# A change to a kernel

A Trainium2 kernel in raw Bass. Each change is traced through the code before it is run; then its result is given, and at the end why.

## The inputs

From the reference program:

~~~python
kernel_name = 'mk_adaln_d1_jaxref_r8_bc00a9'
~~~

The reference program's inputs, by name, type and shape:

~~~text
L0_attn_hidden_states: float32 [8, 512, 128]
L0_attn_Wq: float32 [128, 128]
L0_attn_bq: float32 [128]
L0_attn_Wk: float32 [128, 128]
L0_attn_bk: float32 [128]
L0_attn_Wv: float32 [128, 128]
L0_attn_bv: float32 [128]
L0_attn_Wo: float32 [128, 128]
L0_attn_bo: float32 [128]
L0_attn_rel_emb: float32 [257, 8]
L0_attn_M: float32 [16, 8, 8]
L0_attn_z: float32 [16, 8]
L0_attn_gate_alpha: float32 []
L0_ffn_gate_w: float32 [32, 128]
L0_ffn_gate_bias: float32 [32]
L0_ffn_w_gate: float32 [32, 64, 128]
L0_ffn_w_up: float32 [32, 64, 128]
L0_ffn_w_down: float32 [32, 128, 64]
L0_ffn_sh_gate: float32 [128, 128]
L0_ffn_sh_up: float32 [128, 128]
L0_ffn_sh_down: float32 [128, 128]
L0_c: float32 [8, 128]
L0_wmod: float32 [128, 768]
~~~

## The kernel

This version passes the check below. Parts that the changes do not touch are left out, as marked.

~~~python
from contextlib import ExitStack
import numpy as np
import concourse.bass as bass
from concourse import mybir
F32 = mybir.dt.float32
BF16 = mybir.dt.bfloat16
F32R = mybir.dt.float32r
ALU = mybir.AluOpType
ACT = mybir.ActivationFunctionType
AX_X = mybir.AxisListType.X
P = 128
B, S, D = 8, 512, 128
H, HD = 16, 8
HP = H // 2
KB = S // P
QG = 32
NG = S // QG
MAX_REL = 128
SLOT = 64
PIECES = [(0, 0), (0, 1), (0, 2), (1, 0), (1, 1), (2, 0)]
MROW = HD * len(PIECES)
TW = 2 * S
E, I, G = 32, 64, 8
TOPG, TOPK = 4, 8
BLK = E * I // P
BIG = 3.0e38
SCORE_SCALE = float(1.0 / np.sqrt(np.float32(HD)))
NT = 3
NPAIR = 2
# ... lines 30 to 35 stand in the diff
NGATED = 3
NINNER = 3
# ... lines 38 to 43 stand in the diff
    ctx = ExitStack()
    with ctx:
        def sb(name, shape, dt=F32):
            return ctx.enter_context(nc.sbuf_tensor(name, shape, dt))
        def sem(name):
            return ctx.enter_context(nc.semaphore(name))
        ident = sb("ident", [P, P])
        identb = sb("identb", [P, P], BF16)
        wq, wk, wv, wo = (sb(n, [P, D]) for n in ("wq", "wk", "wv", "wo"))
        bq, bk = sb("bq", [P, 1]), sb("bk", [P, 1])
        bv, bo = sb("bv", [P, D]), sb("bo", [P, 1])
        mod_all = sb("mod_all", [P, 7, B])
        mod_mag = sb("mod_mag", [P, 2, B])
        mz = sb("mz", [P, D + H])
        gate, one_minus_gate = sb("gate", [P, 1]), sb("one_minus_gate", [P, 1])
# ... lines 59 to 74 left out
        x_pre = sb("x_pre", [P, KB, D])
        v_new = x_pre
        mod_pre = sb("mod_pre", [P, 2])
        stats = sb("stats", [P, KB, 6])
        mean_var = sb("mean_var", [P, KB, 2])
        rstd = sb("rstd", [P, KB])
        h_t = sb("h_t", [P, S])
        q_t, k_t = sb("q_t", [P, S]), sb("k_t", [P, S])
        rest = sb("rest", [P, S])
        q_pc, k_pc, far_pc = (sb(n, [P, 3, S], BF16) for n in ("q_pc", "k_pc", "far_pc"))
        q_even, q_odd = sb("q_even", [P, 3, S], BF16), sb("q_odd", [P, 3, S], BF16)
        q_lead = sb("q_lead", [P, HD, S // HD], BF16)
        sigma = sb("sigma", [P, S])
        linear = [sb(n, [P, KB, D]) for n in ("linear_even", "linear_odd")]
        linear_den = sb("linear_den", [P, KB, H])
# ... lines 90 to 97 stand in the diff
        qst = sb("qst", [P, 2, HP, S], BF16)
        qrel = sb("qrel", [P, H, S], BF16)
        probs = sb("probs", [P, 2, H, QU])
        spare = probs[:].rearrange("p a h q -> p (a h q)")
        ctx_t = spare[:, 0:4 * S].rearrange("p (a q) -> p a q", a=4)
        comb_t, attn_t, h2_t = ctx_t[:, 0, :], ctx_t[:, 1, :], ctx_t[:, 3, :]
        h2_nat = spare[:, 2 * S:3 * S].rearrange("p (n d) -> p n d", d=D)
        comb = spare[:, 4 * S:5 * S].rearrange("p (n d) -> p n d", d=D)
        x_res = spare[:, 5 * S:6 * S].rearrange("p (n d) -> p n d", d=D)
        gated = spare[:, 6 * S:9 * S].rearrange("p (a q) -> p a q", a=NGATED)
        silu_g = spare[:, 9 * S:11 * S].rearrange("p (a q) -> p a q", a=2)
        inner = spare[:, 11 * S:14 * S].rearrange("p (a q) -> p a q", a=NINNER)
        y_t = spare[:, 14 * S:15 * S]
        combine_t = sb("combine_t", [3 * E, S], BF16)
        h2_hi, h2_lo = sb("h2_hi", [P, S], F32R), sb("h2_lo", [P, S], F32R)
# ... lines 113 to 143 left out
        ps = ctx.enter_context(nc.psum_tensor("ps", [P, 8, 512], F32))
        bank = [ps[:, n, :] for n in range(8)]
        k_dram = nc.dram_tensor("k_pieces", [2, 3, D, S], BF16, kind="Internal").ap()
        q_dram = nc.dram_tensor("q_pieces", [3, 3, D, S], BF16, kind="Internal").ap()
        max_dram = nc.dram_tensor("max_rows_by_slot", [2, HP, S], BF16, kind="Internal").ap()
# ... lines 149 to 156 left out
        lead_copied, lead_stored, max_stored = sem("lead_copied"), sem("lead_stored"), sem("max_stored")
# ... lines 158 to 167 left out
        content_ready, rel_ready, scores_a, group_maxima, col_max_turned, max_rows_done, max_in = (
            sem(n) for n in ("content_ready", "rel_ready", "scores_a", "group_maxima", "col_max_turned", "max_rows_done", "max_in"))
# ... lines 170 to 177 left out
        logits_done, sigmoid_done, combine_done, combine_turned, combine_t_done = (
            sem(n) for n in ("logits_done", "sigmoid_done", "combine_done", "combine_turned", "combine_t_done"))
# ... lines 180 to 184 left out
        carried = [h_done, x2_done, q_copies_done, stacks_in, content_ready, rel_ready, scores_b, pieces_stored, scores_a,
                   col_max_turned, max_in, exps, pv_done, comb_done, sigma_done, h_turned, far_pieces_done,
                   stored, linear_halves, linear_mm, handed_over, lead_copied, lead_stored,
                   max_stored, inner_done]
# ... lines 189 to 195 left out
        unused = [slice(SLOT * s + MROW, SLOT * (s + 1)) for s in range(2)]
        fills = []
        for s, rows in enumerate(unused):
            own_slot = slice(SLOT * s, SLOT * (s + 1))
            fills += [(qst[own_slot, 1 - s].rearrange("p a q -> p (a q)").bitcast(F32), a["zeros"]),
                      (qst[rows, s].rearrange("p a q -> p (a q)").bitcast(F32), a["zeros"][0:SLOT - MROW])]
            fills += [(qrel[rows, HP * t:HP * (t + 1), :].rearrange("p h q -> p (h q)").bitcast(F32),
                       a["zeros"][0:SLOT - MROW]) for t in range(2)]
            fills += [(dst[rows].rearrange("p a q -> p (a q)").bitcast(F32), a["ones"]) for dst in (kst, kst_far)]
        table_loads = [
            (rel_lead32, a["rel_lead"]), (rel32, a["rel"]), (piece_mask[:], a["piece_mask"]), (wo[:], a["wo"]),
            (w_router[:], a["w_router"]),
            (b_router[:], a["b_router"].partition_broadcast(P)), (sel32[:], a["sel"]),
        ]
        expert_loads = [(wg32, a["wg"]), (wu32, a["wu"]), (wd[:], a["wd"])]
# ... lines 211 to 217 stand in the diff
        ACT_AT = dict(comb=5, attn=8, h2=20, route=23)
        DVE_AT = dict(comb=0, hand=2, residual=11, norm=16, route=26)
        TURN_C = 52
        LEADS = [0] + [2] * 16
# ... lines 222 to 228 stand in the diff
        VALUES = (1, 3, 5, 7)
        POOL_SETS, VEC_SETS = 3, 3
        block = ctx.enter_context(nc.Block())
        @block.sync
        def _(sp):
            def load(pairs, done):
                for dst, src in pairs:
                    sp.dma_start(dst, src).then_inc(done, 16)
            def load_x(b):
                sp.dma_start(x_pre[:], a["x"][bass.ds(b, 1)].rearrange("o (n p) d -> p (o n) d", p=P)
                             ).then_inc(x_in, 16)
            def load_for_output(b):
                sp.wait_ge(pv_done, ONE + NU * (b + 1))
                sp.nop(nofuse=True)
                sp.dma_start(x_res, a["x"][bass.ds(b, 1)].rearrange("o (n p) d -> p (o n) d", p=P)).then_inc(res_in, 16)
            def store_pieces(b, first=False):
                sp.wait_ge(stacks_in, ONE + 16 * N_STACK * b)
                sp.nop(nofuse=True)
# ... lines 247 to 253 left out
                sp.nop(nofuse=True)
                sp.wait_ge(rel_ready, ONE + N_OPS * b)
                sp.dma_start(lead[:].rearrange("p a j -> p (a j)"),
                             lead_dram.rearrange("i (r a) j -> r i (a j)", a=HP)).then_inc(lead_in, 16)
# ... lines 258 to 264 left out
            def load_stacks(b):
                sp.wait_ge(pieces_stored, ONE + 16 * N_STORES * (b + 1))
                sp.nop(nofuse=True)
                sp.wait_ge(scores_b, ONE + KB * NG * b)
                issued = 0
                def issue(dst, src):
                    nonlocal issued
                    sp.dma_start(dst, src).then_inc(stacks_in, 16)
                    issued += 1
                for s in range(2):
                    for r, (pq, _) in enumerate(PIECES):
                        rows = slice(SLOT * s + HD * r, SLOT * s + HD * (r + 1))
                        issue(qst[rows, s], q_dram[0, pq].rearrange("(s d a) q -> s d a q", d=HD, s=2)[s])
                    for r, n, pq, pk in RUNS:
                        rows = slice(SLOT * s + HD * r, SLOT * s + HD * (r + n))
                        for dst, keys in ((kst, k_dram[0]), (kst_far, k_dram[1])):
                            issue(dst[rows].rearrange("p a q -> p (a q)"),
                                  keys[pk:pk + n].rearrange("r (s d a) q -> s r d (a q)", d=HD, s=2)[s])
                        for t in range(2):
                            issue(qrel[rows, HP * t:HP * (t + 1), :].rearrange("p h q -> p (h q)"),
                                  q_dram[1 + s, pq].rearrange("(t d a) q -> t d (a q)", d=HD, t=2)[t].unsqueeze(
# ... lines 286 to 303 stand in the diff
                sp.dma_start(out[bass.ds(b, 1)].rearrange("o (n p) d -> p (o n) d", p=P), x_keep[:]).then_inc(stored, 16)
            load(mod_loads, mod_in)
            load_x(0)
            load(first_loads, first_in)
            load(table_loads, tables_in)
            load(fills, fills_in)
            store_pieces(0, first=True)
# ... lines 311 to 317 stand in the diff
                load_x(b + 1)
# ... lines 319 to 325 stand in the diff
                store_out(t - 1)
            load_for_output(B - 1)
            store_out(B - 2)
            store_out(B - 1)
            sp.wait_ge(stored, ONE + 16 * B)
        @block.gpsimd
        def _(pool):
            for s in carried:
                pool.sem_inc(s, ONE)
            pool.memset(minus_half[:], -0.5).then_inc(pool_set, 1)
            pool.memset(q_even[:], 0.0).then_inc(pool_set, 1)
            pool.memset(q_odd[:], 0.0).then_inc(pool_set, 1)
            def first_norm(b):
                pool.wait_ge(var_done, b + 1)
                pool.tensor_tensor(rstd[:], mean_var[:, :, 1], minus_half[:], ALU.pow).then_inc(rstd_done, 1)
            def query_copies(b):
                pool.wait_ge(q_pieces_done, b + 1)
                pool.nop(nofuse=True)
                pool.wait_ge(pieces_stored, ONE + 16 * N_STORES * b)
                pool.nop(nofuse=True)
                for parity, dst in enumerate((q_even, q_odd)):
                    pool.tensor_copy(dst[:, :, parity:S:2], q_pc[:, :, parity:S:2]).then_inc(q_copies_done, 1)
            def content_operands(b):
                pool.wait_ge(scores_a, ONE + NL * b)
                for part in range(N_OPS):
                    js = slice(part * S // HD // N_OPS, (part + 1) * S // HD // N_OPS)
                    pool.tensor_tensor(content_op[:, js],
                                       q_pc[:, 0, :].rearrange("p (j i) -> p j i", i=HD)[:, js].unsqueeze(2).broadcast_to(
                                           [P, S // HD // N_OPS, HP, HD]),
                                       ownb[:].unsqueeze(1).unsqueeze(3).broadcast_to([P, S // HD // N_OPS, HP, HD]),
                                       ALU.mult).then_inc(content_ready, 1)
            def rel_operands(b):
                pool.wait_ge(lead_in, 16 * (b + 1))
                for part in range(N_OPS):
                    js = slice(part * S // HD // N_OPS, (part + 1) * S // HD // N_OPS)
                    pool.tensor_tensor(rel_op[:, js],
                                       lead[:, :, js].rearrange("p a j -> p j a").unsqueeze(3).broadcast_to(
                                           [P, S // HD // N_OPS, HP, HD]),
                                       ownb[:].unsqueeze(1).unsqueeze(1).broadcast_to([P, S // HD // N_OPS, HP, HD]),
                                       ALU.mult).then_inc(rel_ready, 1)
            def weigh_block(f, n):
                pool.wait_ge(spread_copied, BLK * f + n + 1)
                pool.nop(nofuse=True)
                if n >= NINNER:
                    pool.wait_ge(down_mm, (BLK + 1) * f + n - NINNER + 1)
                    pool.nop(nofuse=True)
# ... lines 372 to 409 left out
        def _(act):
# ... lines 411 to 414 left out
            def turned_h(b):
                act.wait_ge(h_turned, ONE + b + 1)
                act.activation(h_t[:], bank[3], ACT.Identity, bias=mod_pre[:, 0:1],
                               scale=mod_pre[:, 1:2]).then_inc(h_t_done, 1)
            def bias_q(b):
                act.wait_ge(sigma_done, ONE + b)
                act.wait_ge(q_mm, b + 1)
                act.activation(q_t[:], bank[3], ACT.Identity, bias=bq[:]).then_inc(q_biased, 1)
            def bias_k(b):
                act.wait_ge(far_pieces_done, ONE + b)
                act.wait_ge(k_mm, b + 1)
                act.activation(k_t[:], bank[3], ACT.Identity, bias=bk[:]).then_inc(k_biased, 1)
            def copy_lead(b):
                act.wait_ge(q_pieces_done, b + 1)
                act.wait_ge(lead_stored, ONE + 16 * b)
                act.copy(q_lead[:], q_pc[:, 0, :].rearrange("p (j i) -> p i j", i=HD)).then_inc(lead_copied, 1)
            def exp_negative(b):
                act.wait_ge(neg_part_done, b + 1)
                act.activation(sigma[:], sigma[:], ACT.Exp).then_inc(neg_exp_done, 1)
            def copy_combine(b, at):
                act.wait_ge(combine_turned, b + 1)
# ... lines 436 to 442 stand in the diff
                    q0 = QG * (g % UNIT)
                    act.activation(probs[:, u % 2, :, q0:q0 + QG], bank[n % NT].rearrange("p (h q) -> p h q", q=QG),
                                   ACT.Exp, scale=SCORE_SCALE).then_inc(exps, 1)
                    if prepare_next and n == TURN_H:
                        turned_h(b + 1)
                    if prepare_next and n == MM_Q:
                        bias_q(b + 1)
                    if prepare_next and n == MM_K:
                        bias_k(b + 1)
                        copy_lead(b + 1)
                    if prepare_next and n == EXP_NEG:
                        exp_negative(b + 1)
                    if b > 0 and n == TURN_C:
                        copy_combine(b - 1, 3)
            def gate_block(f, n):
# ... lines 458 to 460 left out
                act.activation(silu_g[:, n % 2, :], bank[4], ACT.Silu).then_inc(silu_done, 1)
            def copy_spread(f, n):
# ... lines 463 to 465 left out
                act.copy(spread[:, n % NSPREAD, :], bank[TAIL_BANK]).then_inc(spread_copied, 1)
            def scale_output(f):
                act.wait_ge(kept, 2 * f + 1)
                act.wait_ge(down_mm, (BLK + 1) * (f + 1))
                act.activation(y_t, bank[7], ACT.Identity, scale=mod_y[:, 0:1]).then_inc(y_t_done, 1)
            def after_attend(b, feed, maxima_next):
                act.wait_ge(pv_done, ONE + NU * (b + 1))
                for c in range(2):
                    act.copy(ctx_t[:, c, :], bank[4 + c]).then_inc(ctx_copied_a, 1)
                def steps(h):
                    if h == ACT_AT["comb"]:
                        act.wait_ge(comb_turned, b + 1)
                        act.copy(comb_t, bank[TAIL_BANK]).then_inc(comb_t_done, 1)
                    if h == ACT_AT["attn"]:
                        act.wait_ge(attn_mm, b + 1)
                        act.activation(attn_t, bank[TAIL_BANK], ACT.Identity, bias=mod_post[:, 4:5],
                                       scale=mod_post[:, 0:1]).then_inc(attn_t_done, 1)
                    if h == ACT_AT["h2"]:
                        act.wait_ge(h2_turned, b + 1)
                        act.activation(h2_t, bank[TAIL_BANK], ACT.Identity, bias=mod_post[:, 1:2],
                                       scale=mod_post[:, 2:3]).then_inc(h2_t_done, 1)
                    if h == ACT_AT["route"]:
                        act.wait_ge(logits_done, b + 1)
                        act.activation(score[:], ps[:, TAIL_BANK, 0:KB * E].rearrange("p (n e) -> p n e", e=E),
                                       ACT.Sigmoid).then_inc(sigmoid_done, 1)
# ... lines 491 to 501 left out
                if not maxima_next:
                    copy_combine(b, TAIL_BANK)
# ... lines 504 to 526 left out
        def _(dve):
# ... lines 528 to 537 left out
            def modulation():
                scales, gates = mod_all[:, 1:5:3, :], mod_all[:, 2:6:3, :]
                dve.wait_ge(mod_mm, 1)
                const_link(dve.tensor_copy(mod_all[:, 0:6, :], ps[:, 0, 0:6 * B].rearrange("p (m b) -> p m b", b=B)))
# ... lines 542 to 559 left out
            def variance(link, src, ready):
# ... lines 561 to 563 left out
                dve.nop(nofuse=True)
# ... lines 565 to 575 left out
            def prepare(b, first=False, route_of=None):
# ... lines 577 to 592 left out
                if first:
                    dve.wait_ge(first_in, 16 * len(first_loads))
                    dve.tensor_copy(ownb[:], own[:]).then_inc(masks_ready, 1)
                    dve.tensor_copy(identb[:], ident[:]).then_inc(masks_ready, 1)
# ... lines 597 to 604 left out
                def split(src, pc, done):
                    link(dve.tensor_copy(pc[:, 0, :], src[:]))
                    link(dve.tensor_tensor(rest[:], src[:], pc[:, 0, :], ALU.subtract))
                    link(dve.tensor_copy(pc[:, 1, :], rest[:]))
                    dve.tensor_tensor(pc[:, 2, :], rest[:], pc[:, 1, :], ALU.subtract).then_inc(done, 1)
# ... lines 610 to 618 left out
                dve.wait_ge(scores_a, ONE + NL * b)
                dve.wait_ge(k_biased, b + 1)
                split(k_t, k_pc, k_pieces_done)
                for far in range(2):
                    half = slice(far * S // 2, (far + 1) * S // 2)
                    last = dve.tensor_scalar(k_t[:, half], k_t[:, half], rel_far[:, far:far + 1], None, ALU.add)
# ... lines 625 to 629 left out
                dve.tensor_tensor(v_new[:], bank[3].rearrange("p (n d) -> p n d", d=D),
# ... lines 631 to 633 left out
                for half in range(2):
                    dve.wait_ge(linear_mm, ONE + 2 * b + half + 1)
                    two = ps[:, 3, 0:2 * (D + H)].rearrange("p (n m) -> p n m", m=D + H)
                    den = linear_den[:, 2 * half:2 * half + 2, :]
                    link(dve.tensor_scalar(den, two[:, :, D:D + H], 1e-6, None, ALU.add))
                    link(dve.reciprocal(den, den))
                    link(dve.tensor_scalar(den, den, one_minus_gate[:], None, ALU.mult))
                    dve.tensor_tensor(
                        linear[b % 2][:, 2 * half:2 * half + 2, :].rearrange("p n (h d) -> p n h d", d=HD),
                        two[:, :, 0:D].rearrange("p n (h d) -> p n h d", d=HD),
                        den.unsqueeze(3).broadcast_to([P, 2, H, HD]), ALU.mult).then_inc(linear_halves, 1)
                if count != PREP_LINKS:
                    raise ValueError(f"PREP_LINKS is {count}")
            def hand_over(b):
                dve.wait_ge(v_new_done, b + 1)
                dve.wait_ge(pv_done, ONE + NU * b)
                dve.tensor_copy(v_ones[:, :, :, 0:HD].rearrange("p n h d -> p (n h) d"),
# ... lines 651 to 665 stand in the diff
                dve.wait_ge(silu_done, e + 1)
                dve.wait_ge(up_mm, e + 1)
                if n >= NGATED:
                    dve.wait_ge(inner_done, ONE + BLK * f + n - NGATED + 1)
                dve.tensor_tensor(gated[:, n % NGATED, :], bank[5], silu_g[:, n % 2, :],
                                  ALU.mult).then_inc(gated_done, 1)
            def add_output(f):
                dve.wait_ge(kept, 2 * f + 2)
                dve.wait_ge(y_turned, f + 1)
                dve.tensor_tensor(x_keep[:], bank[OUT_BANK].rearrange("p (n d) -> p n d", d=D), x_keep[:],
                                  ALU.add).then_inc(x2_done, 1)
            def split(b, feed):
                dve.wait_ge(h2_t_done, b + 1)
                if feed:
                    dve.wait_ge(up_mm, (BLK + 1) * b)
# ... lines 681 to 687 left out
            def route(b):
# ... lines 689 to 694 left out
                def rank_groups():
                    dve.wait_ge(sigmoid_done, b + 1)
# ... lines 697 to 707 left out
                    dve.nop(nofuse=True)
# ... lines 709 to 711 left out
                    dve.nop(nofuse=True)
# ... lines 713 to 715 left out
                def choose_experts():
# ... lines 717 to 721 left out
                    dve.nop(nofuse=True)
# ... lines 723 to 725 left out
                    dve.nop(nofuse=True)
# ... lines 727 to 730 left out
                def weigh_experts():
                    link(dve.tensor_tensor(weight[:], score[:], chosen[:], ALU.mult))
                    link(dve.tensor_reduce(weight_sum[:], weight[:], AX_X, ALU.add))
# ... lines 734 to 748 left out
            def after_attend(b, feed, maxima_next):
# ... lines 750 to 755 left out
                def combine_heads():
                    dve.wait_ge(linear_halves, ONE + 2 * (b + 1))
                    dve.wait_ge(ctx_turned, b + 1)
                    local = ps[:, 0:4, :].rearrange("p n (h m) -> p (n h) m", m=32)
# ... lines 760 to 764 left out
                def residual():
                    dve.wait_ge(res_in, 16 * (b + 1))
                    dve.wait_ge(attn_turned, b + 1)
                    dve.tensor_tensor(x1[:], bank[TAIL_BANK].rearrange("p (n d) -> p n d", d=D), x_res,
                                      ALU.add).then_inc(residual_done, 1)
                    dve.wait_ge(residual_done, b + 1)
                def steps(h):
                    if h == DVE_AT["comb"]:
                        combine_heads()
                    if maxima_next and h == DVE_AT["hand"]:
                        hand_over(b + 1)
                    if h == DVE_AT["residual"]:
                        residual()
                        variance(link, x1, var2_done)
                    if h == DVE_AT["norm"]:
                        dve.wait_ge(rstd2_done, b + 1)
                        normalise(x1, h2_nat, h2_done)
                    if not maxima_next and h == DVE_AT["route"]:
                        route(b)
                if feed:
                    dve.wait_ge(kept, 2 * b)
                batch_columns(mod_post, 2, 5, b)
                dve.wait_ge(pv_done, ONE + NU * (b + 1))
                for c in range(2, 4):
                    dve.tensor_copy(ctx_t[:, c, :], bank[4 + c]).then_inc(ctx_copied_v, 1)
# ... lines 790 to 800 stand in the diff
                    steps(3 * k + 2)
                split(b, feed)
                if feed:
                    add_output(b - 1)
                if count != OUT_LINKS:
                    raise ValueError(f"OUT_LINKS is {count}")
            def feed_last(f):
                for n in range(BLK + 1):
                    gate_block(f, n)
                add_output(f)
# ... lines 811 to 818 stand in the diff
                keep(t - 1)
                prepare(t + 1, route_of=t - 1)
                after_attend(t, True, True)
            keep(B - 2)
            route(B - 2)
            after_attend(B - 1, True, False)
            keep(B - 1)
            feed_last(B - 1)
        @block.tensor
        def _(pe):
            pe.wait_ge(silu_c_done, 1)
            for m in range(6):
                last = pe.matmul(ps[:, 0, B * m:B * (m + 1)], wmod[:, D * m:D * (m + 1)], silu_c, start=True, stop=True)
            last.then_inc(mod_mm, 1)
            def turn(dst, src, identity):
                for n in range(KB):
                    last = pe.transpose(dst(n), src(n), identity)
                return last
            def cut(tile, n):
# ... lines 838 to 843 stand in the diff
                pe.matmul(bank[3], w[:], h_t[:], start=True, stop=True).then_inc(done, 1)
            def project_v(b):
                pe.wait_ge(k_biased, b + 1)
                for n in range(KB):
                    last = pe.matmul(cut(bank[3], n), cut(h_t, n), wv[:], start=True, stop=True)
                last.then_inc(v_mm, 1)
            def linear_half(b, half):
                if half == 0:
                    pe.wait_ge(sigma_done, ONE + b + 1)
                    pe.nop(nofuse=True)
                    pe.wait_ge(v_new_done, b + 1)
                else:
                    pe.wait_ge(linear_halves, ONE + 2 * b + 1)
                for n in range(2):
                    last = pe.matmul(ps[:, 3, (D + H) * n:(D + H) * (n + 1)], cut(sigma, 2 * half + n), mz[:],
                                     start=True, stop=True)
                last.then_inc(linear_mm, 1)
            def lead_scores(b, us):
                for u in us:
                    if u % (NL // N_OPS) == 0:
                        part = u // (NL // N_OPS)
                        pe.wait_ge(content_ready, ONE + N_OPS * b + part + 1)
                        pe.nop(nofuse=True)
                        pe.wait_ge(rel_ready, ONE + N_OPS * b + part + 1)
                        pe.nop(nofuse=True)
                    if u == 0:
                        pe.wait_ge(exps, ONE + KB * NG * b)
                        pe.nop(nofuse=True)
                        pe.wait_ge(comb_done, ONE + b)
                        pe.nop(nofuse=True)
                    elif u == 1:
                        pe.wait_ge(linear_halves, ONE + 2 * (b + 1))
                        pe.nop(nofuse=True)
                    else:
                        pe.wait_ge(group_maxima, NL * b + u - NPAIR + 1)
                        pe.nop(nofuse=True)
                    pair = 2 * (u % NPAIR)
                    for s in range(2):
                        rows = slice(SLOT * s, SLOT * (s + 1))
                        pe.matmul(bank[pair + s],
                                  content_op[rows, 2 * u:2 * u + 2].rearrange("p c a i -> p (c a i)"),
                                  k_pc[rows, 0, :], start=True, stop=False, tile_position=(SLOT * s, 0),
                                  skip_group_check=True)
                for u in us:
                    pair = 2 * (u % NPAIR)
                    for c in range(2):
                        j = 2 * u + c
                        t0 = S - 1 - HD * j
                        for s in range(2):
                            rows = slice(SLOT * s, SLOT * (s + 1))
                            last = pe.matmul(ps[SLOT * c:SLOT * (c + 1), pair + s, :],
                                             rel_op[rows, j].rearrange("p a i -> p (a i)"),
# ... lines 896 to 908 stand in the diff
                keys = kst if near(kb, g) else kst_far
                for hp in range(HP):
                    last = pe.matmul(dst.rearrange("p (s a q) -> p a s q", s=2, a=HP)[:, hp], cut(keys[:, hp, :], kb),
                                     qst[:, :, hp, QG * g:QG * (g + 1)], start=(hp == 0),
                                     stop=(hp == HP - 1 and not near(kb, g)), skip_group_check=True)
                by_query = dst.rearrange("p (h q) -> p h q", q=QG)
                for j in range(0, QG if near(kb, g) else 0, 2):
                    q0 = QG * g + j
                    t0 = P * kb - q0 + S - 1
                    last = pe.matmul(by_query[:, :, j:j + 2], rel[:, t0:t0 + P], qrel[:, :, q0:q0 + 2],
# ... lines 919 to 925 stand in the diff
                    if fed is not None:
                        pe.wait_ge(x2_done, ONE + fed)
                        pe.nop(nofuse=True)
                pe.wait_ge(exps, ONE + KB * NG * b + UNIT * (u + 1))
                for c in quarters:
                    for j in range(4):
                        last = pe.matmul(ps[32 * j:32 * (j + 1), 4 + c, QU * half:QU * (half + 1)],
                                         v_ones[:, kb, 4 * c + j, :], probs[:, u % 2, 4 * c + j, :],
                                         start=(u == 0), stop=(kb == KB - 1), tile_position=(0, 32 * j),
                                         skip_group_check=True)
                if 3 in quarters:
                    last.then_inc(pv_done, 1)
            def turn_combine(b, at):
                pe.wait_ge(combine_done, b + 1)
                pe.nop(nofuse=True)
                turn(lambda n: bank[at].bitcast(BF16)[0:3 * E, P * n:P * (n + 1)],
                     lambda n: combine_pc[:, n, :, :].rearrange("p s e -> p (s e)"),
                     identb[:]).then_inc(combine_turned, 1)
# ... lines 944 to 951 stand in the diff
                    if prepare_next and n == TURN_H:
                        turn_h(b + 1)
                    if prepare_next and n == MM_Q:
                        project(b + 1, wq, h_t_done, q_mm)
                    if prepare_next and n == MM_K:
                        project(b + 1, wk, q_biased, k_mm)
                    if prepare_next and n == MM_V:
                        project_v(b + 1)
                    if prepare_next and n == MM_LIN0:
                        linear_half(b + 1, 0)
                    if prepare_next and n == MM_LIN1:
                        linear_half(b + 1, 1)
                    if fed is not None and n == TURN_C:
                        if prepare_next:
                            pe.wait_ge(linear_halves, ONE + 2 * (b + 2))
                            pe.nop(nofuse=True)
# ... lines 968 to 973 left out
            def gate_block(f, n):
# ... lines 975 to 978 left out
                two_part_product(bank[4], wg_hi[:, n, :], wg_lo[:, n, :]).then_inc(gate_mm, 1)
            def up_block(f, n):
                if n >= 1:
                    pe.wait_ge(gated_done, (BLK + 1) * f + n)
                two_part_product(bank[5], wu_hi[:, n, :], wu_lo[:, n, :]).then_inc(up_mm, 1)
            def spread_block(f, n, reader, count):
                pe.wait_ge(reader, count)
                pe.nop(nofuse=True)
                if n >= 1:
                    pe.wait_ge(spread_copied, BLK * f + n)
                    pe.nop(nofuse=True)
                for e in range(2):
                    last = pe.matmul(bank[TAIL_BANK][I * e:I * (e + 1), :],
# ... lines 992 to 994 left out
            def down_block(f, n):
# ... lines 996 to 999 left out
                    pe.wait_ge(gated_done, (BLK + 1) * (f + 1))
                    src = gated[:, n % NGATED, :]
                pe.matmul(bank[7], wd[:, n, :], src, start=(n == 0), stop=(n == BLK)).then_inc(down_mm, 1)
            def turn_output(f):
                pe.wait_ge(y_t_done, f + 1)
                turn(lambda n: cut(bank[OUT_BANK], n), lambda n: cut(y_t, n), ident[:]).then_inc(y_turned, 1)
            def after_attend(b, feed, maxima_next):
                def bank_free(h):
                    spreads = min((h + 1) // 3 - FIRST_BLOCK, BLK)
                    if feed and spreads > 0:
                        pe.nop(nofuse=True)
                        pe.wait_ge(spread_copied, BLK * (b - 1) + spreads)
                        pe.nop(nofuse=True)
                def tail_reader(k):
                    readers = [(PE_AT["comb"], comb_t_done), (PE_AT["attn"], attn_t_done),
# ... lines 1015 to 1020 stand in the diff
                        pe.wait_ge(ctx_copied_a, 2 * b + 2)
                        pe.wait_ge(ctx_copied_v, 2 * b + 2)
                        if maxima_next:
                            pe.nop(nofuse=True)
                            pe.wait_ge(linear_halves, ONE + 2 * (b + 2))
                        if b > 0:
                            pe.nop(nofuse=True)
                            pe.wait_ge(combine_t_done, b)
                        for n in range(KB):
                            for c in range(4):
                                last = pe.transpose(cut(bank[n], c), cut(ctx_t[:, c, :], n), ident[:])
                        last.then_inc(ctx_turned, 1)
                    if h == PE_AT["comb"]:
                        pe.wait_ge(comb_done, ONE + b + 1)
                        bank_free(h)
                        turn(lambda n: cut(bank[TAIL_BANK], n), lambda n: comb[:, n, :], ident[:]).then_inc(comb_turned, 1)
                    if h == PE_AT["attn"]:
                        pe.wait_ge(comb_t_done, b + 1)
                        bank_free(h)
                        pe.matmul(bank[TAIL_BANK], wo[:], comb_t, start=True, stop=True).then_inc(attn_mm, 1)
                    if h == PE_AT["attn_turn"]:
                        pe.wait_ge(attn_t_done, b + 1)
                        bank_free(h)
                        turn(lambda n: cut(bank[TAIL_BANK], n), lambda n: cut(attn_t, n), ident[:]).then_inc(attn_turned, 1)
                    if h == PE_AT["h2"]:
                        pe.wait_ge(h2_done, b + 1)
                        bank_free(h)
                        turn(lambda n: cut(bank[TAIL_BANK], n), lambda n: h2_nat[:, n, :], ident[:]).then_inc(h2_turned, 1)
                    if h == PE_AT["route"]:
                        pe.wait_ge(h2_t_done, b + 1)
                        bank_free(h)
                        for n in range(KB):
                            last = pe.matmul(ps[:, TAIL_BANK, E * n:E * (n + 1)], cut(h2_t, n), w_router[:],
                                             start=True, stop=True)
                        last.then_inc(logits_done, 1)
                for k in range(SLOTS):
                    n = k - FIRST_BLOCK
                    steps(3 * k)
                    leads = range(LEAD_AT[k], LEAD_AT[k + 1]) if maxima_next and k < len(LEADS) else range(0)
                    lead_scores(b + 1, leads)
                    steps(3 * k + 1)
                    if feed and 0 <= n <= BLK:
                        gate_block(b - 1, n)
                        up_block(b - 1, n)
                    if feed and 0 <= n < BLK:
                        spread_block(b - 1, n, *tail_reader(k))
# ... lines 1067 to 1074 stand in the diff
                    bank_free(3 * SLOTS)
                    turn_combine(b, TAIL_BANK)
                if feed:
                    turn_output(b - 1)
                pe.wait_ge(h2_split, b + 1)
            def feed_last(f):
                pe.wait_ge(x2_done, ONE + f)
                pe.nop(nofuse=True)
                for n in range(BLK + 1):
                    gate_block(f, n)
                    up_block(f, n)
                    if n < BLK:
                        spread_block(f, n, combine_t_done, f + 1)
                    if n >= 2:
                        down_block(f, n - 2)
                down_block(f, BLK - 1)
                down_block(f, BLK)
                turn_output(f)
            pe.wait_ge(first_in, 16 * len(first_loads))
            turn_h(0)
            project(0, wq, h_t_done, q_mm)
            project(0, wk, q_biased, k_mm)
            project_v(0)
            linear_half(0, 0)
            linear_half(0, 1)
# ... lines 1100 to 1107 stand in the diff
            pe.wait_ge(experts_in, 16 * len(expert_loads))
            attend(0, True)
            after_attend(0, False, True)
            for t in range(1, B - 1):
                attend(t, True, t - 1)
                after_attend(t, True, True)
            attend(B - 1, False, B - 2)
            after_attend(B - 1, True, False)
            feed_last(B - 1)
def _layouts(v):
    f = np.float32
    t = lambda w: np.ascontiguousarray(np.asarray(w).T)
    by_dim = lambda w: np.asarray(w).reshape(2, HP, HD, -1).transpose(0, 2, 1, 3).reshape(D, -1)
    keys_of = np.clip(np.arange(2)[:, None] - (np.arange(TW) - (S - 1))[None, :], -MAX_REL, MAX_REL) + MAX_REL
    table = np.asarray(v["L0_attn_rel_emb"])[keys_of]
    rel = np.zeros((2, SLOT, TW), f)
    for r in range(len(PIECES)):
        rel[:, HD * r:HD * (r + 1)] = table.transpose(0, 2, 1)
    piece_mask = np.zeros((2, SLOT, 3), f)
# ... lines 1127 to 1130 left out
    rel_far = np.stack([np.tile(np.repeat(np.asarray(v["L0_attn_rel_emb"])[r], HP), 2) for r in (2 * MAX_REL, 0)], 1)
    mz = np.zeros((P, D + H), f)
    for h in range(H):
        rows = slice(SLOT * (h // HP) + h % HP, SLOT * (h // HP + 1), HP)
# ... lines 1135 to 1141 left out
    return {
        "x": np.asarray(v["L0_attn_hidden_states"]), "c": t(v["L0_c"]),
        "rel_lead": np.tile(np.ascontiguousarray(rel_lead.transpose(2, 0, 1)).reshape(SLOT, TW), (2, 1)), "rel_far": rel_far,
# ... lines 1145 to 1155 left out
        "zeros": np.zeros((SLOT, HP * S // 2), f),
        "ones": np.full((SLOT - MROW, HP * S // 2), 0x3F803F80, np.uint32).view(f),
# ... lines 1158 to 1173 left out
~~~

## The check

Each version is built for the chip and then run in the instruction-level simulator with its race detector on. The run must end, and the outputs must be finite and agree with the reference within bounds. A version can fail by a data race, a semaphore race, a deadlock, NaN or inf, wrong values, a read of memory that it has not written, or a refusal by the build. The simulator fills memory that was never written with NaN and refuses most reads of bytes that still belong to an earlier tile.

## Change 1, to the kernel above

~~~diff
--- before.py
+++ after.py
@@ -30,6 +30,7 @@
 QL = 16
 NL = S // QL
 TAIL_BANK, OUT_BANK = 6, 4
+MAX_BANK = (TAIL_BANK, 3)
 UNIT = 8
 NU = KB * NG // UNIT
 QU = QG * UNIT
@@ -38,6 +39,9 @@
 NSPREAD = 2
 ONE = 1
 PREP_LINKS, OUT_LINKS, ROUTE_LINKS = 18, 5, 21
+def tile_of(n):
+    half, rest = divmod(n, KB * NG // 2)
+    return rest // UNIT, half * UNIT + rest % UNIT
 def near(kb, g):
     return abs(kb - g * QG // P) <= 1
 def build(nc, a, out):
@@ -90,8 +94,8 @@
         lead = sb("lead", [P, HP, S // HD], BF16)
         content_op = sb("content_op", [P, S // HD, HP, HD], BF16)
         rel_op = sb("rel_op", [P, S // HD, HP, HD], BF16)
-        col_max = sb("col_max", [P, 2, NL], BF16)
-        max_rows = sb("max_rows", [2 * NL, P], BF16)
+        col_max = sb("col_max", [P, 2, 2, NL // 2], BF16)
+        max_rows = sb("max_rows", [NL, 2, P], BF16)
         v_ones = sb("v_ones", [P, KB, H, 32])
         kst = sb("kst", [P, HP, S], BF16)
         kst_far = sb("kst_far", [P, HP, S], BF16)
@@ -211,7 +215,6 @@
         N_STORES = 5
         RUNS = [(0, 3, 0, 0), (3, 2, 1, 0), (5, 1, 2, 0)]
         N_STACK = 2 * (len(PIECES) + 4 * len(RUNS))
-        N_MAX = 2
         N_OPS = 4
         TURN_H, MM_Q, MM_K, MM_V, EXP_NEG, MM_LIN0, MM_LIN1 = 18, 21, 26, 34, 37, 42, 48
         PE_AT = dict(context=0, comb=5, attn=8, attn_turn=11, h2=20, route=23)
@@ -222,7 +225,7 @@
         LEAD_AT = [sum(LEADS[:k]) for k in range(len(LEADS) + 1)]
         if LEAD_AT[-1] != NL:
             raise ValueError(f"NL is {LEAD_AT[-1]}")
-        TURN_AT = len(LEADS)
+        TURN_AT = (9, len(LEADS))
         FIRST_BLOCK = 0
         SECOND_NORM = 5
         SLOTS = FIRST_BLOCK + BLK + 2
@@ -286,18 +289,20 @@
                                       0).broadcast_to([n, HD, HP * S]))
                 if issued != N_STACK:
                     raise ValueError(f"N_STACK is {issued}")
-            def load_maxima(b):
-                sp.wait_ge(max_in, ONE + 32 * b)
+            def load_maxima(b, half):
+                columns = slice(half * S // 2, (half + 1) * S // 2)
+                sp.wait_ge(max_in, ONE + 32 * (2 * b + half))
                 sp.nop(nofuse=True)
-                sp.wait_ge(max_rows_done, b + 1)
+                sp.wait_ge(max_rows_done, 2 * b + half + 1)
                 for s in range(2):
-                    sp.dma_start(max_dram[s].rearrange("a (u x) -> u a x", x=QL),
-                                 max_rows[NL * s:NL * (s + 1), :].rearrange("u (a x) -> u a x", a=HP)
+                    sp.dma_start(max_dram[s, :, columns].rearrange("a (u x) -> u a x", x=QL),
+                                 max_rows[NL // 2 * s:NL // 2 * (s + 1), half, :].rearrange("u (a x) -> u a x", a=HP)
                                  ).then_inc(max_stored, 16)
-                sp.wait_ge(max_stored, ONE + 32 * (b + 1))
+                sp.wait_ge(max_stored, ONE + 32 * (2 * b + half + 1))
                 sp.nop(nofuse=True)
                 for s in range(2):
-                    sp.dma_start(qst[SLOT * s + MROW:SLOT * s + MROW + 1, s], max_dram[s:s + 1]).then_inc(max_in, 16)
+                    sp.dma_start(qst[SLOT * s + MROW:SLOT * s + MROW + 1, s, :, columns],
+                                 max_dram[s:s + 1, :, columns]).then_inc(max_in, 16)
             def store_out(b):
                 sp.wait_ge(x2_done, ONE + b + 1)
                 sp.nop(nofuse=True)
@@ -311,7 +316,8 @@
             sp.wait_ge(fills_in, 16 * len(fills))
             sp.nop(nofuse=True)
             load_stacks(0)
-            load_maxima(0)
+            load_maxima(0, 0)
+            load_maxima(0, 1)
             def one_batch(b):
                 sp.wait_ge(handed_over, ONE + b + 1)
                 sp.nop(nofuse=True)
@@ -319,7 +325,8 @@
                 store_pieces(b + 1)
                 load_for_output(b)
                 load_stacks(b + 1)
-                load_maxima(b + 1)
+                load_maxima(b + 1, 0)
+                load_maxima(b + 1, 1)
             one_batch(0)
             for t in range(1, B - 1):
                 one_batch(t)
@@ -436,7 +443,7 @@
                 act.copy(combine_t[:], bank[at].bitcast(BF16)[0:3 * E, 0:S]).then_inc(combine_t_done, 1)
             def attend(b, prepare_next):
                 for n in range(KB * NG):
-                    kb, g, u = n // NG, n % NG, n // UNIT
+                    (kb, g), u = tile_of(n), n // UNIT
                     if n % UNIT == 0:
                         act.wait_ge(pv_done, ONE + NU * b + max(u - 1, 0))
                     act.wait_ge(scores_b, ONE + KB * NG * b + n + 1)
@@ -651,15 +658,17 @@
                                 v_new[:].rearrange("p n (h d) -> p (n h) d", d=HD)).then_inc(handed_over, 1)
             def lead_maxima(b, u):
                 if u == 0:
-                    dve.wait_ge(col_max_turned, ONE + b)
+                    dve.wait_ge(col_max_turned, ONE + 2 * b)
                 dve.wait_ge(scores_a, ONE + NL * b + u + 1)
                 pair = 2 * (u % NPAIR)
-                dve.tensor_reduce(col_max[:, :, u], ps[:, pair:pair + 2, :], AX_X, ALU.max).then_inc(group_maxima, 1)
-            def negate_maxima(b):
-                dve.wait_ge(max_stored, ONE + 32 * b)
-                dve.wait_ge(col_max_turned, ONE + b + 1)
-                dve.tensor_scalar(max_rows[:].rearrange("r (a c i) -> r c a i", a=HP, c=2),
-                                  bank[0].bitcast(BF16)[0:2 * NL, 0:P].rearrange("r (c a i) -> r c a i", a=HP, c=2),
+                dve.tensor_reduce(col_max[:, u // (NL // 2), :, u % (NL // 2)], ps[:, pair:pair + 2, :], AX_X, ALU.max).then_inc(group_maxima, 1)
+            def negate_maxima(b, half):
+                if b > 0:
+                    dve.wait_ge(max_stored, ONE + 32 * (2 * b + half - 1))
+                dve.wait_ge(col_max_turned, ONE + 2 * b + half + 1)
+                dve.tensor_scalar(max_rows[:, half, :].rearrange("r (a c i) -> r c a i", a=HP, c=2),
+                                  bank[MAX_BANK[half]].bitcast(BF16)[0:NL, 0:P].rearrange(
+                                      "r (c a i) -> r c a i", a=HP, c=2),
                                   -1.0, None, ALU.mult).then_inc(max_rows_done, 1)
             def gate_block(f, n):
                 e = (BLK + 1) * f + n
@@ -790,11 +799,13 @@
                 for k in range(SLOTS):
                     n = k - FIRST_BLOCK
                     steps(3 * k)
+                    if maxima_next and k == TURN_AT[0] + 1:
+                        negate_maxima(b + 1, 0)
                     if maxima_next and k < len(LEADS):
                         for u in range(LEAD_AT[k], LEAD_AT[k + 1]):
                             lead_maxima(b + 1, u)
-                    if maxima_next and k == TURN_AT:
-                        negate_maxima(b + 1)
+                    if maxima_next and k == TURN_AT[1]:
+                        negate_maxima(b + 1, 1)
                     steps(3 * k + 1)
                     if feed and 0 <= n <= BLK:
                         gate_block(b - 1, n)
@@ -811,8 +822,10 @@
             prepare(0, first=True)
             hand_over(0)
             for u in range(NL):
+                if u == NL // 2 + 1:
+                    negate_maxima(0, 0)
                 lead_maxima(0, u)
-            negate_maxima(0)
+            negate_maxima(0, 1)
             prepare(1)
             after_attend(0, False, True)
             for t in range(1, B - 1):
@@ -838,6 +851,8 @@
                 return tile[:, P * n:P * (n + 1)]
             def turn_h(b):
                 pe.wait_ge(h_done, ONE + b + 1)
+                pe.nop(nofuse=True)
+                pe.wait_ge(max_rows_done, 2 * b)
                 turn(lambda n: cut(bank[3], n), lambda n: x_pre[:, n, :], ident[:]).then_inc(h_turned, 1)
             def project(b, w, before, done):
                 pe.wait_ge(before, b + 1)
@@ -896,13 +911,13 @@
                                              rel_lead[rows, t0:t0 + S], start=False, stop=True,
                                              tile_position=(SLOT * s, SLOT * c), skip_group_check=True)
                     last.then_inc(scores_a, 1)
-            def turn_col_max(b):
-                pe.wait_ge(group_maxima, NL * (b + 1))
+            def turn_col_max(b, half):
+                pe.wait_ge(group_maxima, NL * b + NL // 2 * (half + 1))
                 pe.nop(nofuse=True)
-                pe.transpose(bank[0].bitcast(BF16)[0:2 * NL, 0:P], col_max[:].rearrange("p s u -> p (s u)"),
-                             identb[:]).then_inc(col_max_turned, 1)
+                pe.transpose(bank[MAX_BANK[half]].bitcast(BF16)[0:NL, 0:P],
+                             col_max[:, half].rearrange("p s u -> p (s u)"), identb[:]).then_inc(col_max_turned, 1)
             def full_scores(b, n):
-                kb, g = n // NG, n % NG
+                kb, g = tile_of(n)
                 dst = bank[n % NT]
                 if n >= NT:
                     pe.wait_ge(exps, ONE + KB * NG * b + n - NT + 1)
@@ -919,7 +934,7 @@
                                      start=False, stop=(j == QG - 2), skip_group_check=True)
                 last.then_inc(scores_b, 1)
             def values(b, u, quarters, fed):
-                kb, half = u // 2, u % 2
+                half, kb = u // KB, u % KB
                 if u == 0 and 0 in quarters:
                     pe.wait_ge(handed_over, ONE + b + 1)
                     pe.nop(nofuse=True)
@@ -944,8 +959,11 @@
             def attend(b, prepare_next, fed=None):
                 pe.wait_ge(stacks_in, ONE + 16 * N_STACK * (b + 1))
                 pe.nop(nofuse=True)
-                pe.wait_ge(max_in, ONE + 16 * N_MAX * (b + 1))
+                pe.wait_ge(max_in, ONE + 32 * (2 * b + 1))
                 for n in range(KB * NG):
+                    if n == KB * NG // 2:
+                        pe.wait_ge(max_in, ONE + 32 * (2 * b + 2))
+                        pe.nop(nofuse=True)
                     full_scores(b, n)
                     if n >= UNIT and n % UNIT in VALUES:
                         values(b, n // UNIT - 1, [VALUES.index(n % UNIT)], fed)
@@ -1015,6 +1033,8 @@
                                (PE_AT["attn_turn"], residual_done), (PE_AT["h2"], h2_t_done),
                                (PE_AT["route"], sigmoid_done)]
                     passed = [done for at, done in readers if at <= 3 * k + 1]
+                    if maxima_next and k > TURN_AT[0]:
+                        return max_rows_done, 2 * b + 3
                     return (passed[-1], b + 1) if passed else (combine_t_done, b)
                 def steps(h):
                     if h == PE_AT["context"]:
@@ -1067,8 +1087,11 @@
                     if feed and 2 <= n < BLK + 2:
                         down_block(b - 1, n - 2)
                     steps(3 * k + 2)
-                    if maxima_next and k == TURN_AT:
-                        turn_col_max(b + 1)
+                    if maxima_next and k == TURN_AT[0]:
+                        bank_free(3 * k + 2)
+                        turn_col_max(b + 1, 0)
+                    if maxima_next and k == TURN_AT[1]:
+                        turn_col_max(b + 1, 1)
                 if feed:
                     down_block(b - 1, BLK)
                 if not maxima_next:
@@ -1100,8 +1123,10 @@
             pe.wait_ge(masks_ready, 2)
             pe.wait_ge(rel_lead_ready, 1)
             for u in range(NL):
+                if u == NL // 2 + 1:
+                    turn_col_max(0, 0)
                 lead_scores(0, [u])
-            turn_col_max(0)
+            turn_col_max(0, 1)
             pe.wait_ge(consts_ready, 4)
             pe.wait_ge(vec_set, VEC_SETS)
             pe.wait_ge(tables_in, 16 * len(table_loads))
~~~

### Trace

1. Hunks in order.
- MAX_BANK = (6, 3): PSUM banks for the two halves of the maxima.
- `tile_of`: new (kb, g) order.
- `col_max` is [P, 2, 2, 16], `max_rows` is [32, 2, P].
- N_MAX is gone; TURN_AT = (9, 17).
- `load_maxima(b, half)`: max_dram, the MROW row of qst, max_in, max_stored, max_rows_done. Its calls are doubled.
- ACT attend uses `tile_of`.
- `lead_maxima` and `negate_maxima` take halves, with new waits and banks. DVE calls sit at k == 10 and k == 17, and in the prologue.
- PE `turn_h` gains a wait. `turn_col_max` takes a half. `full_scores` and `values` use the new order.
- PE attend has two max_in waits. `tail_reader` gains a max_rows_done case. New turn calls at k == 9 and k == 17, and in the prologue.

2. Tile order. KB*NG = 64. n=0 gives (0,0); n=31 gives (3,7); n=32 gives (0,8); n=63 gives (3,15). For the values, u=0..3 have half 0 with kb 0..3, and u=4..7 have half 1. Score tiles n=8u..8u+7 hold kb=u%4 and groups of the same half, and ACT places them at `q0 = QG * (g % UNIT)`. All three agree.

3. Does `start=(u == 0)` still serve columns 256..511? The Trainium skill on PSUM says that a first matmul clears the bits of the whole bank on its quadrant. At u=0 each j clears quadrant j of bank 4+c. u=1..3 accumulate in columns 0..255 only. u=4 finds clear bits in 256..511 and overwrites, then u=5..7 add. The values are right.

4. Shapes. `col_max[:, half]` is [P, 2, 16], flattened to 32 columns; the transpose gives [32, 128] bf16 from the start of the bank, an even unit-step run. Rows 0..15 are s=0 and 16..31 are s=1. The DMA takes `max_rows[NL // 2 * s:NL // 2 * (s + 1), half, :]` into columns half*256 + 16u + x. Column u of half 1 is lead 16+u, hence query 256+16u. This agrees. The DVE write to col_max [P, 2] has one element for each s. Legal.

5. Semaphore counts. (b, h) stores reach ONE+32(2b+h+1). `negate_maxima(b, 0)` waits for 32(2b-1), the end of store (b-1, 0), whose slot it rewrites. Half 1 waits for 32*2b, the end of (b-1, 1). For b=0 half 1 is skipped too, and nothing earlier was there. SP waits for each full 32 before the next pair, so no count is filled by a later DMA. max_in has the same shape: attend waits for 32(2b+1), then for 32(2b+2) at n=32.

6. Does the half-1 load into qst race with PE in tiles n=0..31? Those read `QG * g:QG * (g + 1)` with g ≤ 7, columns 0..255. The DMA writes 256..511 of the row. Disjoint. The half-0 load for b+1 follows `load_stacks(b+1)`, which waits for scores_b of all 64 tiles of b.

7. Bank 3, half 1. `turn_col_max(b+1, 1)` waits for all 32 maxima, so the reduces of banks 2 and 3 are over. DVE reads bank 3; the next writer is `turn_h` at n=18, which waits for max_rows_done ≥ 2b for its own b, both halves of the batch before. For the last batch the combine turn at n=52 follows the max_in wait at n=32, whose chain contains max_rows_done. Full scores use banks 0..2. Closed.

8. Progress. LEAD_AT[9]=16 and LEAD_AT[10]=18, so PE issues leads 16 and 17 at k=9 and then the half-0 turn. DVE does maxima 16 and 17 at k=9 and negates at k=10 before 18. PE's turn needs group_maxima 16, already due. In the prologue PE turns before lead 17 and DVE negates before reducing lead 17. No cycle. SLOTS is 18, so k=17 exists.

9. Bank 6, half 0, with feed (b ≥ 1). At k=9 `bank_free(29)` computes min(30//3, 16)=10 and waits for spread_copied 16(b-1)+10. Spread 9 itself waited on `tail_reader(9)`, which is sigmoid_done since 23 ≤ 28. So the logits have been read. At k=10 onwards spreads wait for max_rows_done 2b+3, which is (b+1, half 0). Ordered.

10. Bank 6, half 0, without feed: `after_attend(0, False, True)`. At h=23 (k=7) PE writes the logits to `ps[:, TAIL_BANK, ...]` and increments logits_done. ACT then reads the bank with Sigmoid and increments sigmoid_done. At k=9 PE calls `bank_free(29)`, guarded by `if feed and spreads > 0`: it waits for nothing. Spread blocks are under `if feed`, so `tail_reader` is never used either. What remains is `pe.wait_ge(group_maxima, NL * b + NL // 2 * (half + 1))`, that is 48.

11. Does group_maxima 48 imply the sigmoid? It is DVE's reduce of lead 15 of batch 1, at k=8. DVE before it runs combine_heads, hand_over, residual, variance and normalise; none waits on sigmoid_done, since `route(b)` runs there only when `not maxima_next`. Batch 0 is routed in the later `prepare(2, route_of=0)`. PE's leads 14..17 wait on group_maxima, content_ready and rel_ready. The Pool's order is partly left out, but its printed operand builders wait on scores_a and lead_in. ACT increments that PE awaits up to here (among them exps, ctx_copied_a, comb_t_done, attn_t_done, h2_t_done) come before the sigmoid in ACT's order.

12. Did earlier traffic order this bank? Before the change PE's next write to bank 6 after batch 0's logits was in `values`, behind `exps`, which ACT raises after the sigmoid. The new transpose comes earlier than that. It writes partitions 0..31 of bank 6, columns the logits occupy, while ACT may be reading the same bank and quadrant. The Trainium skill on PSUM lists TensorE write against ScalarE read there as a collision that is not arbitrated.

13. Prologue use of bank 6, `turn_col_max(0, 0)`: no printed earlier reader of bank 6; modulation uses bank 0. DVE's read is ordered by col_max_turned, and later `values` by the max_in chain.

14. Weighing: counts, shapes, accumulation and the other bank hold. An open pair is batch 0's Sigmoid read of bank 6 against PE's half-0 maxima transpose, with no semaphore path between them. In time the sigmoid probably ends first, so values would likely be right, but a race detector that follows ordering should report it. Forecast: a data race in `after_attend(0, False, True)`.

Verdict before the run: it fails with a data race (chance of passing: 10 in 100).

### Result

The version failed with a data race.

~~~text
PsumBankConflict: PSUM bank conflict (core 0): PE WRITE(ps) and the earlier Activation READ(ps) both use PSUM bank 6, partitions 0-31, and nothing orders them: the earlier instruction is Activation instruction #84 and engine PE is only synchronized with Activation instructions through #83.
Prior Instruction I-1851 : ACT Activation wait:S[logits_done]>=1 out=[dt.float32@score_set:[[128, 128], [1, 128]]] in=[dt.float32@ps_set+3072:[[4096, 128], [1, 128]], 0, 1, 0] func=ActivationFunctionType.Sigmoid  update:S[sigmoid_done]++1
Current Instruction I-8316 :  PE Matmult out=[dt.bfloat16@ps_set+6144:[[8192, 32], [1, 128]]] in=[dt.bfloat16@identb_set:[[128, 128], [1, 128]], dt.bfloat16@col_max_set:[[64, 128], [1, 32]]] start_tensor_calc=True stop_tensor_calc=True is_transpose=True tile_size=(128, 32) tile_position=(0, 0)  update:S[col_max_turned]++1
~~~

## Trying a fix

Steps 10 to 12 found it: the Sigmoid (`sigmoid_done`, Activation #84) is the earlier bank 6 reader, and the transpose incrementing `col_max_turned` is the PE write, with PE synchronized through #83. PE needs a wait on `sigmoid_done` before that half-0 turn, whether or not `feed` holds.

~~~diff
--- before.py
+++ after.py
@@ -1090,4 +1090,6 @@
                     if maxima_next and k == TURN_AT[0]:
                         bank_free(3 * k + 2)
+                        pe.wait_ge(sigmoid_done, b + 1)
+                        pe.nop(nofuse=True)
                         turn_col_max(b + 1, 0)
                     if maxima_next and k == TURN_AT[1]:
~~~

The wait orders the transpose after the Sigmoid of the same batch. PE issued those logits at k=7, so the wait needs nothing PE still owes; with feed, spread 9 already waited for this count. The next `sigmoid_done` increment needs later logits from PE, so the count is safe. Bank 3 and the later spreads remain ordered as traced. The remaining risk is a second conflict, or an order in left-out ACT lines, that the early stop hid. Chance of passing: 84 in 100.

The patched version passed the check.

The pass confirms that the wait closes the reported conflict, and the check finds no second fault behind it; the patched version was not run on a chip. The cause's "whether or not `feed` holds" is too wide: with `feed`, spread 9 and `bank_free` already give this order, so the wait is redundant there. In batch 0 it removes the unsafe overlap of Sigmoid and turn, and the work behind it in PE's queue waits too; both halves of the maxima remain.

## Why change 1 failed

The rule comes from the Trainium skill on PSUM: a TensorE write and a ScalarE read of one bank and 32-partition quadrant must be ordered by a semaphore. Before the change the turn used bank 0, and bank 6 was next written in `values`, behind `exps`. By that page a chip does not arbitrate an overlap: it raises an error and colliding reads mostly return wrong data. Whether these two would overlap was not run.

The trace in hindsight. The forecast of a data race in `after_attend(0, False, True)` was right. Steps 10 and 11 decided it and hold: the `feed` guard empties `bank_free`, and the count 32·1 + 16·1 = 48 belongs to lead 15, reduced at k=8.

The message settles the doubt in step 11 about Pool's partly unseen order: no path through Pool covered the Sigmoid. Step 14's "In time the sigmoid probably ends first" was a guess about timing, and no run shows it.

To carry over. When a PSUM bank gets a new access, or one placed earlier than before, check in every call variant that its waits imply that the last access by another engine to the same bank and 32-partition quadrant has finished. A helper guarded by a flag such as `feed` may wait for nothing in one of them.
